# A change to a kernel

A Trainium2 kernel in raw Bass. Each change is traced through the code before it is run; then its result is given, and at the end why.

## The inputs

From the reference program:

~~~python
kernel_name = 'mk_conv_seq_d2_conv_nhwc512_r4_1bac5c'
~~~

The reference program's inputs, by name, type and shape:

~~~text
x: float32 [4, 16, 16, 128]
L0_conv_ln_g: float32 [128]
L0_conv_ln_b: float32 [128]
L0_conv_wq: float32 [128, 128]
L0_conv_bq: float32 [128]
L0_conv_wv: float32 [128, 128]
L0_conv_bv: float32 [128]
L0_conv_dw_w: float32 [128, 1, 7, 7]
L0_conv_dw_b: float32 [128]
L0_conv_pw_w: float32 [2, 128, 1, 1]
L0_conv_mq_w: float32 [128, 128]
L0_conv_mq_b: float32 [128]
L0_conv_mk_w: float32 [128, 128]
L0_conv_mk_b: float32 [128]
L0_conv_mv_w: float32 [128, 128]
L0_conv_mv_b: float32 [128]
L0_conv_mo_w: float32 [128, 128]
L0_conv_mo_b: float32 [128]
L0_conv_mlp_w: float32 [128, 128]
L0_conv_mlp_b: float32 [128]
L1_conv_gn_gamma: float32 [128]
L1_conv_gn_beta: float32 [128]
L1_conv_wq: float32 [128, 128]
L1_conv_bq: float32 [128]
L1_conv_wk: float32 [128, 128]
L1_conv_bk: float32 [128]
L1_conv_wv: float32 [128, 128]
L1_conv_bv: float32 [128]
L1_conv_wo: float32 [128, 128]
L1_conv_bo: float32 [128]
~~~

## The kernel

This version passes the check below. Parts that the changes do not touch are left out, as marked.

~~~python
from contextlib import ExitStack
import concourse.bass as bass
from concourse import mybir
from concourse.alu_op_type import AluOpType as ALU
F32 = mybir.dt.float32
BF16 = mybir.dt.bfloat16
ACT = mybir.ActivationFunctionType
AX = mybir.AxisListType
P = 128
B, H, W, C = 4, 16, 16, 128
HW = H * W
S = HW // P
T = B * S
NH = 8
HD = C // NH
G = 2
PAIRS = NH // 2
KS, R = 7, 2
OH, OW = H // R, W // R
PIX = OH * OW
VW = 2 * HD + 2
LN_EPS, GN_EPS = 1e-5, 1e-6
GROUP = C // 32
PHASES = R * R
BLK = C // PHASES
N_WARM = 8
# ... lines 27 to 32 left out
SHIFTS = sorted(((sy, sx) for sy in SHIFT_1D for sx in SHIFT_1D), key=lambda s: s != (0, 0))
WD_CHUNK = 4
PACKS = {
    "early": [("dw_q", len(SHIFTS) * PHASES), ("ln_g", 1), ("ln_b", 1), ("pw", 2), ("dw_b", 1), ("bq", 1), ("mq_b", 1), ("bv", 1),
              ("mk_b", 1), ("mv_b", 1), ("gn_gamma", 1), ("gn_beta", 1), ("bq1", 1), ("bk1", 1), ("bv1", 1), ("mlp_b", 1),
              ("ident32", BLK), ("ident", P), ("wq_conv", C)],
    "fold": [("wqT", C), ("mq_w", C), ("wvT", C), ("mk_w", C), ("mv_w", C)],
    "mid": [("mo_w", C), ("head_of", NH), ("ones_mask", 2), ("grid_x", G * PIX), ("grid_y", S * G * PIX)],
    "late": [("mlp_w", C), ("wv1T", C), ("wo1", C), ("wq1", C), ("wk1", C), ("group_mean", P), ("group_rest", P)],
}
ROWS = ["bq_conv", "ln_b", "mo_b", "bo1"]
# ... lines 44 to 49 left out
PLACE = {pack: columns(parts) for pack, parts in PACKS.items()}
def build(nc, x, early, fold, mid, late, rows, ln_rows, out):
    ctx = ExitStack()
    with ctx:
        def sb(name, shape, dt=F32):
            return ctx.enter_context(nc.sbuf_tensor(name, shape, dt))
        def sem(name):
            return ctx.enter_context(nc.semaphore(name))
        bank = [ctx.enter_context(nc.psum_tensor(f"bank{i}", [P, 512], F32)) for i in range(8)]
        x_hw = sb("x_hw", [P, T, C])
        x_st = sb("x_st", [P, B, S * C])
        packs = {n: sb(f"pack_{n}", [P, PLACE[n][1]]) for n in PACKS}
        row = sb("row", [1, len(ROWS) * C])
        gb = sb("gb", [P, 2 * C])
        ones_row = sb("ones_row", [1, P])
# ... lines 65 to 69 left out
        def w(name):
            for n, (at, _) in PLACE.items():
                if name in at:
                    return packs[n][:, at[name][0]:at[name][1]]
            raise KeyError(name)
        def r(name):
            i = ROWS.index(name)
            return row[:, i * C:(i + 1) * C]
# ... lines 78 to 88 left out
        m_kv = sb("m_kv", [P, 2 * C])
        w_vo = sb("w_vo", [P, C])
        cols = sb("cols", [P, 3])
        cols1 = sb("cols1", [P, 3])
# ... lines 93 to 97 left out
        out_bias = sb("out_bias", [P, C])
        x_res = sb("x_res", [P, T, C])
# ... lines 100 to 103 left out
        qh = sb("qh", [P, T * P])
        tanh = sb("tanh", [P, 2, 2, G * PIX])
# ... lines 106 to 111 left out
        bilin = sb("bilin", [P, 2, S, G * PIX])
        sampled = sb("sampled", [P, B, PIX])
        k_t = sb("k_t", [P, B, PIX])
        k_blk = sb("k_blk", [P, B, NH, PIX])
        v_blk = sb("v_blk", [P, B, PAIRS, VW])
        smax = sb("smax", [P, 2, NH])
        s_sub = sb("s_sub", [P, 2, NH, PIX])
        p_t = sb("p_t", [P, 2, PAIRS, P])
        recip = sb("recip", [P, 2, NH])
        att = sb("att", [P, 2, C])
        att_t = sb("att_t", [P, 2, P])
# ... lines 123 to 125 left out
        zve = sb("zve", [P, T])
# ... lines 127 to 168 left out
        def halves(h):
            return slice(4 * h, 4 * h + 4)
# ... lines 171 to 175 left out
            dst = bank[5][k * BLK:(k + 1) * BLK, 0:G * PIX].rearrange("p (yb x) -> p yb x", x=OW)[:, G * y0:G * y1, x0:x1_]
            return src, dst
        GN_SETS = [range(0, 2), range(2, 4)]
        def value_half(copy, eng, e, g, done):
            h = slice(e * PIX, (e + 1) * PIX)
            eng.wait_ge(s["v_mm"], g + 1)
            eng.wait_ge(s["vones_set"], 1)
            copy(v_blk[h, 2 * g:2 * g + 2, :, e * HD:(e + 1) * HD].rearrange("p b j d -> p (b j) d"),
                 bank[g][h, 0:G * PAIRS * HD].rearrange("p (n d) -> p n d", d=HD)).then_inc(done, 1)
        def query_image(b):
            at = HW if b == 1 else 0
            return bank[max(b - 1, 0)][:, at:at + HW]
        def probs_out(copy, eng, b, t):
            eng.wait_ge(s[f"p1t{t}_mm"], b + 1)
            if b >= 2:
# ... lines 191 to 194 left out
        def zt_bank(b):
            return bank[2 if b % 2 == 0 else 7]
# ... lines 197 to 217 left out
        def _(pool):
# ... lines 219 to 241 left out
            pool.tensor_copy(v_blk[:, :, :, 2 * HD:VW],
                             w("ones_mask").unsqueeze(1).unsqueeze(1).to_broadcast([P, B, PAIRS, 2])).then_inc(s["vones_set"], 1)
            norm_affine(1)
            pool.wait_ge(s["bilin_ok"], G)
            pool.wait_ge(s["msabias_ok"], 1)
            pool.wait_ge(s["xst_in"], 16)
            pool.tensor_tensor(x_res[:, :, :], x_st[:, :, :].rearrange("p b (s c) -> p (b s) c", s=S),
                               msa_bias[:, :].unsqueeze(1).to_broadcast([P, T, C]), ALU.add).then_inc(s["xres_ok"], 1)
            for b in range(G, B):
                pool.wait_ge(s["k_ok"], 1)
                pool.tensor_tensor(k_blk[:, b], k_t[:, b].unsqueeze(1).to_broadcast([P, NH, PIX]),
                                   w("head_of").unsqueeze(2).to_broadcast([P, NH, PIX]), ALU.mult).then_inc(s["kblk_p"], 1)
            pool.wait_ge(s["late_in"], 16)
            pool.tensor_scalar(mlp_wg[:, :], w("mlp_w"), w("ln_g"), None, ALU.mult).then_inc(s["mlpw_ok"], 1)
            def z_scale(b):
                pool.wait_ge(s["zve_ok"], b + 1)
                pool.tensor_tensor(zrs[:, 2 * b:2 * b + 2], zve[:, 2 * b:2 * b + 2], neg_half[:, 0:2], ALU.pow).then_inc(s["zrs_ok"], 1)
            def residual(b):
                pool.wait_ge(s["z_ok"], 2 * b + 2)
                pool.wait_ge(s["outbias_ok"], 1)
                pool.tensor_tensor(z_res[:, 2 * b:2 * b + 2, :], z[:, 2 * b:2 * b + 2, :],
# ... lines 263 to 268 left out
            pool.tensor_scalar(wq1g[:, :], w("wq1"), w("gn_gamma"), None, ALU.mult)
            pool.tensor_scalar(wk1g[:, :], w("wk1"), w("gn_gamma"), None, ALU.mult)
# ... lines 271 to 282 left out
        def _(act):
# ... lines 284 to 299 left out
            def gelu_half(g):
                act.wait_ge(s["conv_mm"], g + 1)
                act.activation(o_act[:, 2 * g:2 * g + 2].rearrange("c b y x -> c y b x"),
                               bank[5][:, 0:G * PIX].rearrange("c (y b x) -> c y b x", b=G, x=OW), ACT.Gelu, bias=w("dw_b")).then_inc(s["gelu_ok"], 1)
            def tanh_half(g):
                act.wait_ge(s["coord_mm"], g + 1)
                act.activation(tanh[:, g].rearrange("p d q -> p (d q)"), bank[1][:, 0:2 * G * PIX], ACT.Tanh).then_inc(s["tanh_ok"], 1)
            def hats_half(g):
                act.wait_ge(s["dy_ok"], g + 1)
                act.activation(abs_y[:, g], dist_y[:, g].rearrange("p s q -> p (s q)"), ACT.Abs).then_inc(s["ay_ok"], 1)
                act.wait_ge(s["ay_ok"], g + 1)
                act.activation(hat_y[:, g].rearrange("p s q -> p (s q)"), abs_y[:, g], ACT.Relu, scale=-1.0, bias=1.0).then_inc(s["hy_ok"], 1)
            phases_out(0)
            act.activation(scratch[:, 1:2], eps[:, :], ACT.Gelu)
# ... lines 314 to 331 left out
            act.wait_ge(s["msabias_mm"], 1)
            act.copy(msa_bias[:, :], bank[6][:, 0:C]).then_inc(s["msabias_ok"], 1)
            hats_half(1)
            def fold_out():
                act.wait_ge(s["fold1_mm"], 1)
                act.copy(w_vo[:, :], bank[7][:, 0:C]).then_inc(s["w_vo_ok"], 1)
                for j, name in enumerate(("bq1", "bk1", "mlp_b")):
                    act.activation(cols1[:, j:j + 1], bank[7][:, C + j:C + j + 1], ACT.Identity, bias=w(name)).then_inc(s["cols1_ok"], 1)
            def query_out():
                act.wait_ge(s["qh_mm"], 2)
                act.activation(qh[:, 512:1024], bank[7][:, :], ACT.Identity, bias=cols[:, 0:1]).then_inc(s["qh_ok"], 1)
            def key_out():
                act.wait_ge(s["k_mm"], 2)
                act.activation(k_t[:, G:B, :].rearrange("c b q -> c (b q)"), bank[2][:, 0:G * PIX], ACT.Identity,
                               bias=cols[:, 1:2]).then_inc(s["k_ok"], 1)
            def exp_tile(i):
                act.wait_ge(s["pt_mm"], i + 1)
                if i >= 2:
                    act.wait_ge(s["av_mm"], i - 1)
                act.activation(p_t[:, i % 2].rearrange("p j q -> p (j q)"), bank[5 + i % 2][:, :], ACT.Exp).then_inc(s["exp_ok"], 1)
            def att_tile(i):
                act.wait_ge(s["attt_mm"], i + 1)
                if i >= 2:
                    act.wait_ge(s["msa_mm"], i - 1)
                act.copy(att_t[:, i % 2], bank[0][:, 0:P]).then_inc(s["attt_ok"], 1)
            def zt_image(b):
                act.wait_ge(s["zt_mm"], b + 1)
                act.copy(z_t[:, 2 * b:2 * b + 2, :].rearrange("c s q -> c (s q)"), zt_bank(b)[:, 0:HW]).then_inc(s["zt_ok"], 1)
            def gelu_image(b):
                act.wait_ge(s["mlp_mm"], b + 1)
                act.activation(gel_t[:, b], bank[3 + b][:, 0:HW], ACT.Gelu, bias=cols1[:, 2:3]).then_inc(s["gel_ok"], 1)
            for i in range(T - 1):
                if i >= 2:
# ... lines 365 to 371 left out
                if i == 3:
                    fold_out()
            act.wait_ge(s["outbias_mm"], 1)
            act.copy(out_bias[:, :], bank[7][:, 0:C]).then_inc(s["outbias_ok"], 1)
            exp_tile(T - 1)
            att_tile(T - 3)
            zt_image(0)
# ... lines 379 to 415 left out
        def _(dve):
# ... lines 417 to 454 left out
            def rows_apart(g):
                dve.wait_ge(s["tanh_ok"], g + 1)
                dve.wait_ge(s["mid_in"], 16)
                dve.scalar_tensor_tensor(out=dist_y[:, g], in0=tanh[:, g, 1].unsqueeze(1).to_broadcast([P, S, G * PIX]), scalar=scale,
                                         in1=gy, op0=ALU.mult, op1=ALU.add).then_inc(s["dy_ok"], 1)
            def sample_weights(g):
                dve.scalar_tensor_tensor(out=dist_x[:, g], in0=tanh[:, g, 0], scalar=scale,
                                         in1=gx, op0=ALU.mult, op1=ALU.add).then_inc(s["dx_ok"], 1)
                dve.wait_ge(s["dx_ok"], g + 1)
                dve.tensor_scalar(falling_x[:, g], dist_x[:, g], -1.0, 1.0, ALU.mult, ALU.add).then_inc(s["fx_ok"], 1)
                dve.wait_ge(s["fx_ok"], g + 1)
                dve.scalar_tensor_tensor(out=hat_x[:, g], in0=dist_x[:, g], scalar=1.0,
                                         in1=falling_x[:, g], op0=ALU.add, op1=ALU.min).then_inc(s["hx_ok"], 1)
            def bilinear(g):
                dve.wait_ge(s["hx_ok"], g + 1)
                dve.wait_ge(s["hy_ok"], g + 1)
                dve.scalar_tensor_tensor(out=bilin[:, g], in0=hat_x[:, g].unsqueeze(1).to_broadcast([P, S, G * PIX]), scalar=0.0,
                                         in1=hat_y[:, g], op0=ALU.max, op1=ALU.mult).then_inc(s["bilin_ok"], 1)
            def sample_out(g):
                dve.wait_ge(s["interp_mm"], g + 1)
                dve.tensor_copy(sampled[:, 2 * g:2 * g + 2, :].rearrange("p b t -> p (b t)"), bank[g][:, 0:G * PIX]).then_inc(s["sampled_ok"], 1)
            rows_apart(0)
            sample_weights(0)
            bilinear(0)
            sample_out(0)
            dve.wait_ge(s["k_mm"], 1)
            dve.wait_ge(s["cols_ok"], 3)
            for b in range(G):
                dve.scalar_tensor_tensor(out=k_blk[:, b], in0=bank[2][:, b * PIX:(b + 1) * PIX].unsqueeze(1).to_broadcast([P, NH, PIX]),
                                         scalar=cols[:, 1:2], in1=w("head_of").unsqueeze(2).to_broadcast([P, NH, PIX]),
                                         op0=ALU.add, op1=ALU.mult).then_inc(s["kblk_ok"], 1)
            value_half(dve.tensor_copy, dve, 0, 0, s["v_even"])
            def scores(i):
                return bank[3 + i % 2][:, :].rearrange("p (h q) -> p h q", h=NH)
            def max_tile(i):
                dve.wait_ge(s["s_mm"], i + 1)
                dve.tensor_reduce(smax[:, i % 2], scores(i), AX.X, ALU.max).then_inc(s["smax_ok"], 1)
            def shift_tile(i):
                dve.wait_ge(s["smax_ok"], i + 1)
                if i >= 2:
                    dve.wait_ge(s["pt_mm"], i - 1)
                dve.tensor_tensor(s_sub[:, i % 2], scores(i), smax[:, i % 2].unsqueeze(2).to_broadcast([P, NH, PIX]),
                                  ALU.subtract).then_inc(s["ssub_ok"], 1)
            def av(i):
                return bank[5 + i % 2][:, 0:PAIRS * VW].rearrange("p (j d) -> p j d", d=VW)
            def recip_tile(i):
                dve.wait_ge(s["av_mm"], i + 1)
                dve.reciprocal(recip[:, i % 2].rearrange("p (j e) -> p j e", e=2), av(i)[:, :, 2 * HD:VW]).then_inc(s["recip_ok"], 1)
            def norm_tile(i):
                dve.wait_ge(s["recip_ok"], i + 1)
                if i >= 2:
                    dve.wait_ge(s["attt_mm"], i - 1)
                dve.tensor_tensor(att[:, i % 2].rearrange("p (j e d) -> p j e d", j=PAIRS, e=2),
                                  av(i)[:, :, 0:2 * HD].rearrange("p j (e d) -> p j e d", e=2),
                                  recip[:, i % 2].rearrange("p (j e) -> p j e", e=2).unsqueeze(3).to_broadcast([P, PAIRS, 2, HD]),
                                  ALU.mult).then_inc(s["att_ok"], 1)
            def z_tile(i):
                dve.wait_ge(s["msa_mm"], i + 1)
                dve.wait_ge(s["xres_ok"], 1)
                dve.tensor_tensor(z[:, i], bank[1][:, 0:C], x_res[:, i], ALU.add).then_inc(s["z_ok"], 1)
            def z_stats(i):
                dve.wait_ge(s["z_ok"], i + 1)
                dve.bn_stats(zst[:, i], z[:, i]).then_inc(s["zst_ok"], 1)
            def z_aggr(i):
                dve.wait_ge(s["zst_ok"], i + 1)
                dve.bn_aggr(zmv[:, i], zst[:, i]).then_inc(s["zmv_ok"], 1)
            def z_var(b):
                dve.wait_ge(s["zmv_ok"], 2 * b + 2)
                dve.tensor_scalar(zve[:, 2 * b:2 * b + 2], zmv[:, 2 * b:2 * b + 2, 1], LN_EPS, None, ALU.add).then_inc(s["zve_ok"], 1)
            def zhat_image(b):
                dve.wait_ge(s["zrs_ok"], b + 1)
                for i in (2 * b, 2 * b + 1):
                    dve.tensor_scalar(z_hat[:, i], z[:, i], zmv[:, i, 0:1], zrs[:, i:i + 1], ALU.subtract, ALU.mult).then_inc(s["zhat_ok"], 1)
# ... lines 528 to 530 left out
            def x1_residual(b):
                dve.wait_ge(s["gelt_mm"], b + 1)
                dve.wait_ge(s["zres_ok"], b + 1)
                dve.tensor_tensor(x1_res[:, 2 * b:2 * b + 2], bank[3 + b][:, HW:2 * HW].rearrange("p (s c) -> p s c", s=S),
                                  z_res[:, 2 * b:2 * b + 2], ALU.add).then_inc(s["x1res_ok"], 1)
            max_tile(0)
            shift_tile(0)
            rows_apart(1)
            for i in range(T - 1):
                max_tile(i + 1)
                if i >= 3:
                    z_stats(i - 3)
                shift_tile(i + 1)
# ... lines 544 to 546 left out
                    sample_out(1)
                if i >= 3:
                    z_aggr(i - 3)
                if i >= 1:
                    recip_tile(i - 1)
                if i >= 2:
                    z_tile(i - 2)
                if i >= 1:
                    norm_tile(i - 1)
                if i == 1:
                    value_half(dve.tensor_copy, dve, 0, 1, s["v_even"])
                if i >= 4 and i % 2 == 0:
# ... lines 559 to 592 left out
            def finish_tile(b, t):
                i = 2 * b + t
                dve.wait_ge(s["x1res_ok"], b + 1)
                dve.wait_ge(s["av1_mm"], i + 1 if b >= 2 else 2 * b + 2)
                dve.reciprocal(rec1[:, i:i + 1], av_bank(b, t)[:, t * HW + C:t * HW + C + 1]).then_inc(s["rec1_ok"], 1)
                dve.wait_ge(s["rec1_ok"], i + 1)
                dve.scalar_tensor_tensor(out=y[:, i], in0=av_bank(b, t)[:, t * HW:t * HW + C], scalar=rec1[:, i:i + 1], in1=x1_res[:, i],
                                         op0=ALU.mult, op1=ALU.add).then_inc(s["y_ok"], 1)
            def finish_image(b):
                for t in range(S):
                    finish_tile(b, t)
            z_stats(T - 4)
            zhat_image(1)
            recip_tile(T - 2)
            norm_tile(T - 2)
            z_aggr(T - 4)
            z_tile(T - 3)
            z_stats(T - 3)
            recip_tile(T - 1)
            norm_tile(T - 1)
            z_aggr(T - 3)
# ... lines 614 to 663 left out
        def _(pe):
            def mm(o, l, r_, start=True, stop=True, **k):
                return pe.matmul(o, l, r_, start=start, stop=stop, **k)
            def keep_warm(n, at=4):
                for _ in range(n):
                    mm(bank[at][:, :], warm[:, :], warm[:, :].unsqueeze(1).to_broadcast([P, 4, P]))
# ... lines 670 to 690 left out
            def conv_half(g, first, last):
                if first == 0:
                    pe.wait_ge(s["qph_a"], g + 1)
                    pe.wait_ge(s["qph_v"], g + 1)
                    if g == 1:
                        pe.wait_ge(s["gelu_ok"], 1)
                for n in range(first, last):
                    if g == 0 and (n == 0 or n % WD_CHUNK == 0):
                        pe.wait_ge(s["wd_ok"], n // WD_CHUNK + 1)
                    for k in range(PHASES):
                        src, dst = conv_views(n, g, k)
                        m = mm(dst, wd[:, n, k], src, start=(n == 0), stop=(n == len(SHIFTS) - 1), skip_group_check=True)
                if last == len(SHIFTS):
                    m.then_inc(s["conv_mm"], 1)
# ... lines 705 to 733 left out
            def query_half(h):
                pe.wait_ge(s["m_q_ok"], 1)
                pe.wait_ge(s["xln_ok"], h + 1)
                mm(bank[(4, 7)[h]][:, :], m_q[:, :], x_ln[:, halves(h), :].rearrange("p t c -> p (t c)")).then_inc(s["qh_mm"], 1)
            def coord_half(g):
                pe.wait_ge(s["gelu_ok"], g + 1)
                if g == 1:
                    pe.wait_ge(s["tanh_ok"], 1)
                for d in range(2):
                    m = mm(bank[1][:, d * G * PIX:(d + 1) * G * PIX], w("pw")[:, 1 - d:2 - d].to_broadcast([P, P]),
                           o_act[:, 2 * g:2 * g + 2].rearrange("c b y x -> c (b y x)"))
                m.then_inc(s["coord_mm"], 1)
            def residual_bias():
                pe.wait_ge(s["cols_ok"], 3)
                pe.wait_ge(s["mid_in"], 16)
                mm(bank[6][:, 0:C], cols[:, 2:3].to_broadcast([P, P]), w("mo_w"), stop=False)
                mm(bank[6][:, 0:C], ones_row[:, :], r("mo_b"), start=False).then_inc(s["msabias_mm"], 1)
            def fold_second():
                pe.wait_ge(s["late_in"], 16)
                pe.wait_ge(s["qh_ok"], 2)
                mm(bank[7][:, 0:C], w("wv1T"), w("wo1"))
                mm(bank[7][:, C:C + 1], w("wq1"), w("gn_beta"))
                mm(bank[7][:, C + 1:C + 2], w("wk1"), w("gn_beta"))
                mm(bank[7][:, C + 2:C + 3], w("mlp_w"), w("ln_b")).then_inc(s["fold1_mm"], 1)
            def sample_half(g):
                pe.wait_ge(s["bilin_ok"], g + 1)
                for b in range(G):
                    for t in range(S):
                        for e in range(2):
                            m = mm(bank[g][e * PIX:(e + 1) * PIX, b * PIX:(b + 1) * PIX], bilin[:, g, t, b * PIX:(b + 1) * PIX],
                                   x_hw[:, 2 * (G * g + b) + t].rearrange("p (t e) -> p t e", e=2)[:, :, e],
                                   start=(t == 0), stop=(t == S - 1))
                m.then_inc(s["interp_mm"], 1)
            def key_half(g):
                pe.wait_ge(s["sampled_ok"], g + 1)
                pe.wait_ge(s["m_kv_ok"], 1)
                if g == 1:
                    pe.wait_ge(s["kblk_ok"], G)
                mm(bank[2][:, 0:G * PIX], m_kv[:, 0:C], sampled[:, 2 * g:2 * g + 2, :].rearrange("p b t -> p (b t)")).then_inc(s["k_mm"], 1)
                for b in range(G):
                    for e in range(2):
                        m = mm(bank[g][e * PIX:(e + 1) * PIX, b * PIX:(b + 1) * PIX], sampled[:, G * g + b],
                               m_kv[:, C:2 * C].rearrange("p (j e d) -> p j e d", j=PAIRS, e=2)[:, :, e])
                m.then_inc(s["v_mm"], 1)
            def score_tile(i):
                b = i // S
                if b < G:
                    pe.wait_ge(s["kblk_ok"], b + 1)
                else:
                    pe.wait_ge(s["kblk_p"], b - G + 1)
                if i % 4 == 0:
                    pe.wait_ge(s["qh_ok"], i // 4 + 1)
                if i >= 2:
                    pe.wait_ge(s["ssub_ok"], i - 1)
                mm(bank[3 + i % 2][:, :], qh[:, i * P:(i + 1) * P], k_blk[:, b].rearrange("p h q -> p (h q)")).then_inc(s["s_mm"], 1)
            def transpose_scores(i):
                pe.wait_ge(s["ssub_ok"], i + 1)
                if i == 0:
                    pe.wait_ge(s["gelu_ok"], G)
                if i == 1:
                    pe.wait_ge(s["msabias_ok"], 1)
                if i >= 2:
                    pe.wait_ge(s["att_ok"], i - 1)
                for j in range(PAIRS):
                    m = pe.transpose(bank[5 + i % 2][:, j * P:(j + 1) * P],
                                     s_sub[:, i % 2, 2 * j:2 * j + 2].rearrange("p h q -> p (h q)"), w("ident"))
                m.then_inc(s["pt_mm"], 1)
            def value_tile(i):
                b = i // S
                pe.wait_ge(s["exp_ok"], i + 1)
                pe.wait_ge(s["v_even"], b // G + 1)
                pe.wait_ge(s["v_odd"], b // G + 1)
                for j in range(PAIRS):
                    m = mm(bank[5 + i % 2][:, j * VW:(j + 1) * VW], p_t[:, i % 2, j], v_blk[:, b, j])
                m.then_inc(s["av_mm"], 1)
            def att_transpose(i):
                pe.wait_ge(s["att_ok"], i + 1)
                if i >= 1:
                    pe.wait_ge(s["attt_ok"], i)
                pe.transpose(bank[0][:, 0:P], att[:, i % 2], w("ident")).then_inc(s["attt_mm"], 1)
            def out_project(i):
                pe.wait_ge(s["attt_ok"], i + 1)
                if i == 0:
                    pe.wait_ge(s["v_even"], G)
                    pe.wait_ge(s["v_odd"], G)
                if i >= 1:
                    pe.wait_ge(s["z_ok"], i)
                mm(bank[1][:, 0:C], att_t[:, i % 2], w("mo_w")).then_inc(s["msa_mm"], 1)
            def z_transpose(b):
                pe.wait_ge(s["z_ok"], 2 * b + 2)
                if b == 0:
                    pe.wait_ge(s["k_ok"], 1)
                elif b == 1:
                    pe.wait_ge(s["outbias_ok"], 1)
                else:
                    pe.wait_ge(s["x1t_ok"], b - 1)
                for t in range(S):
                    pe.transpose(zt_bank(b)[:, HW + t * P:HW + (t + 1) * P], z[:, 2 * b + t], w("ident"))
                pe.wait_ge(s["zhat_ok"], 2 * b + 2)
                for t in range(S):
                    m = pe.transpose(zt_bank(b)[:, t * P:(t + 1) * P], z_hat[:, 2 * b + t], w("ident"))
                m.then_inc(s["zt_mm"], 1)
            def mlp_image(b):
                pe.wait_ge(s["zt_ok"], b + 1)
                pe.wait_ge(s["mlpw_ok"], 1)
                if b < 2:
                    pe.wait_ge(s["ssub_ok"], T - 1 + b)
                else:
                    pe.wait_ge(s["att_ok"], T)
                mm(bank[3 + b][:, 0:HW], mlp_wg[:, :], z_t[:, 2 * b:2 * b + 2, :].rearrange("c s q -> c (s q)")).then_inc(s["mlp_mm"], 1)
            N = len(SHIFTS)
            conv_half(0, 0, 6)
# ... lines 846 to 854 left out
            conv_half(1, 8, N)
            score_tile(0)
            coord_half(1)
            score_tile(1)
            residual_bias()
            query_half(1)
            for i in range(T - 1):
                transpose_scores(i)
                if i >= 1:
                    value_tile(i - 1)
                if i >= 2:
                    out_project(i - 2)
                if i + 2 < T:
                    score_tile(i + 2)
                    if i >= 1:
                        att_transpose(i - 1)
                if i == 0:
                    sample_half(1)
                if i == 1:
# ... lines 874 to 876 left out
            def gelu_transpose(b):
                pe.wait_ge(s["gel_ok"], b + 1)
                for t in range(S):
                    m = pe.transpose(bank[3 + b][:, HW + t * P:HW + (t + 1) * P], gel_t[:, b, t * P:(t + 1) * P], w("ident"))
                m.then_inc(s["gelt_mm"], 1)
            def gn_mean(n):
                i = slice(GN_SETS[n].start, GN_SETS[n].stop)
                pe.wait_ge(s["gmv_ok"], i.stop)
                if n == 0:
                    pe.wait_ge(s["attt_ok"], T)
                else:
                    pe.wait_ge(s["gmean_ok"], n)
                mm(bank[0][:, i], w("group_rest"), gmv[:, i, 0]).then_inc(s["dev_mm"], 1)
            def gn_spread(n):
                i = slice(GN_SETS[n].start, GN_SETS[n].stop)
                variance = bank[0][:, B + i.start:B + i.stop]
                pe.wait_ge(s["dev2_ok"], i.stop)
                mm(variance, w("group_mean"), gmv[:, i, 1], stop=False)
                mm(variance, w("group_mean"), dev2[:, i], start=False)
                mm(bank[0][:, 2 * B + i.start:2 * B + i.stop], w("group_mean"), gmv[:, i, 0]).then_inc(s["gvar_mm"], 1)
# ... lines 897 to 937 left out
            def value_rows(b, t):
                pe.wait_ge(s["v1_ok"], b + 1)
                pe.wait_ge(s["v1ones_set"], 1)
                pe.wait_ge(s[f"p1t{t}_ok"], b + 1)
                if (b, t) == (0, 0):
                    pe.wait_ge(s["x1t_ok"], B)
                elif t == 0 and b < 3:
                    pe.wait_ge(s["y_ok"], 2 * b)
                elif b == 3:
                    pe.wait_ge(s["k1_ok"], 3 + t)
                elif b == 2:
                    pe.wait_ge(s["v1_ok"], B)
                for j in range(S):
                    m = mm(av_bank(b, t)[:, t * HW:t * HW + C + 1], p1_t[:, b % 2, t, j], v1[:, b, j], start=(j == 0), stop=(j == S - 1))
                m.then_inc(s["av1_mm"], 1)
            def value_image(b):
                for t in range(S):
                    value_rows(b, t)
            z_transpose(0)
            pe.wait_ge(s["w_vo_ok"], 1)
            pe.wait_ge(s["cols1_ok"], 3)
            mm(bank[7][:, 0:C], w("bv1").to_broadcast([P, P]), w("wo1"), stop=False)
            mm(bank[7][:, 0:C], w("gn_beta").to_broadcast([P, P]), w_vo[:, :], start=False, stop=False)
            mm(bank[7][:, 0:C], ones_row[:, :], r("bo1"), start=False).then_inc(s["outbias_mm"], 1)
            transpose_scores(T - 1)
            att_transpose(T - 3)
            value_tile(T - 2)
            out_project(T - 3)
            z_transpose(1)
            value_tile(T - 1)
            att_transpose(T - 2)
            mlp_image(0)
            mlp_image(1)
            out_project(T - 2)
            att_transpose(T - 1)
            keep_warm(2, 6)
            out_project(T - 1)
            gelu_transpose(0)
            gelu_transpose(1)
            keep_warm(2, 6)
            gn_mean(0)
            keep_warm(2, 6)
            gn_spread(0)
            z_transpose(2)
            z_transpose(3)
# ... lines 983 to 1010 left out
def kernel(**inputs):
# ... lines 1012 to 1018 left out
    const = {
        "ident": np.eye(P, dtype=f32),
        "ident32": (p[:, None] % BLK == np.arange(BLK)[None, :]).astype(f32),
        "head_of": (p[:, None] // HD == np.arange(NH)[None, :]).astype(f32),
        "ones_mask": (p[:, None] // PIX == np.arange(2)[None, :]).astype(f32),
        "group_rest": (np.eye(P) - (p[:, None] // GROUP == p[None, :] // GROUP) / GROUP).astype(f32),
        "group_mean": ((p[:, None] // GROUP == p[None, :] // GROUP) / GROUP).astype(f32),
# ... lines 1026 to 1028 left out
    const["grid_x"] = (np.tile(centre, G * OH)[None, :] - (p % W)[:, None]).astype(f32)
    const["grid_y"] = np.concatenate([np.tile(np.repeat(centre, OW), G)[None, :] - (t * (P // W) + p // W)[:, None]
# ... lines 1031 to 1061 left out
    args = [nc.dram_tensor(n, a.shape, mybir.dt.from_np(a.dtype), kind="ExternalInput").ap() for n, a in arrays.items()]
    out = nc.dram_tensor("out", (B, HW, C), F32, kind="ExternalOutput").ap()
# ... lines 1064 to 1067 left out
~~~

## The check

Each version is built for the chip and then run in the instruction-level simulator with its race detector on. The run must end, and the outputs must be finite and agree with the reference within bounds. A version can fail by a data race, a semaphore race, a deadlock, NaN or inf, wrong values, a read of memory that it has not written, or a refusal by the build. The simulator fills memory that was never written with NaN and refuses most reads of bytes that still belong to an earlier tile.

## Change 1, to the kernel above

~~~diff
--- before.py
+++ after.py
@@ -37,7 +37,7 @@
               ("mk_b", 1), ("mv_b", 1), ("gn_gamma", 1), ("gn_beta", 1), ("bq1", 1), ("bk1", 1), ("bv1", 1), ("mlp_b", 1),
               ("ident32", BLK), ("ident", P), ("wq_conv", C)],
     "fold": [("wqT", C), ("mq_w", C), ("wvT", C), ("mk_w", C), ("mv_w", C)],
-    "mid": [("mo_w", C), ("head_of", NH), ("ones_mask", 2), ("grid_x", G * PIX), ("grid_y", S * G * PIX)],
+    "mid": [("mo_w", C), ("head_of", 2), ("ones_mask", 2), ("grid_x", G * PIX), ("grid_y", S * G * PIX)],
     "late": [("mlp_w", C), ("wv1T", C), ("wo1", C), ("wq1", C), ("wk1", C), ("group_mean", P), ("group_rest", P)],
 }
 ROWS = ["bq_conv", "ln_b", "mo_b", "bo1"]
@@ -55,7 +55,9 @@
             return ctx.enter_context(nc.sbuf_tensor(name, shape, dt))
         def sem(name):
             return ctx.enter_context(nc.semaphore(name))
-        bank = [ctx.enter_context(nc.psum_tensor(f"bank{i}", [P, 512], F32)) for i in range(8)]
+        bank0 = ctx.enter_context(nc.psum_tensor("bank0", [P, 512], F32))
+        score = ctx.enter_context(nc.psum_tensor("score", [P, PAIRS, 512], F32))
+        bank = [bank0] + [score[:, j] for j in range(PAIRS)] + [ctx.enter_context(nc.psum_tensor(f"bank{i}", [P, 512], F32)) for i in range(5, 8)]
         x_hw = sb("x_hw", [P, T, C])
         x_st = sb("x_st", [P, B, S * C])
         packs = {n: sb(f"pack_{n}", [P, PLACE[n][1]]) for n in PACKS}
@@ -112,7 +114,7 @@
         bilin = sb("bilin", [P, 2, S, G * PIX])
         sampled = sb("sampled", [P, B, PIX])
         k_t = sb("k_t", [P, B, PIX])
-        k_blk = sb("k_blk", [P, B, NH, PIX])
+        k_blk = sb("k_blk", [P, 2, B, PIX])
         v_blk = sb("v_blk", [P, B, PAIRS, VW])
         smax = sb("smax", [P, 2, NH])
         s_sub = sb("s_sub", [P, 2, NH, PIX])
@@ -176,12 +178,15 @@
             dst = bank[5][k * BLK:(k + 1) * BLK, 0:G * PIX].rearrange("p (yb x) -> p yb x", x=OW)[:, G * y0:G * y1, x0:x1_]
             return src, dst
         GN_SETS = [range(0, 2), range(2, 4)]
+        def tile_bank(i):
+            return bank[5 + i % 3]
+        ATT_T, MSA = slice(HW, HW + P), slice(HW + P, HW + 2 * P)
         def value_half(copy, eng, e, g, done):
             h = slice(e * PIX, (e + 1) * PIX)
             eng.wait_ge(s["v_mm"], g + 1)
             eng.wait_ge(s["vones_set"], 1)
             copy(v_blk[h, 2 * g:2 * g + 2, :, e * HD:(e + 1) * HD].rearrange("p b j d -> p (b j) d"),
-                 bank[g][h, 0:G * PAIRS * HD].rearrange("p (n d) -> p n d", d=HD)).then_inc(done, 1)
+                 bank[0][h, 0:G * PAIRS * HD].rearrange("p (n d) -> p n d", d=HD)).then_inc(done, 1)
         def query_image(b):
             at = HW if b == 1 else 0
             return bank[max(b - 1, 0)][:, at:at + HW]
@@ -247,10 +252,9 @@
             pool.wait_ge(s["xst_in"], 16)
             pool.tensor_tensor(x_res[:, :, :], x_st[:, :, :].rearrange("p b (s c) -> p (b s) c", s=S),
                                msa_bias[:, :].unsqueeze(1).to_broadcast([P, T, C]), ALU.add).then_inc(s["xres_ok"], 1)
-            for b in range(G, B):
-                pool.wait_ge(s["k_ok"], 1)
-                pool.tensor_tensor(k_blk[:, b], k_t[:, b].unsqueeze(1).to_broadcast([P, NH, PIX]),
-                                   w("head_of").unsqueeze(2).to_broadcast([P, NH, PIX]), ALU.mult).then_inc(s["kblk_p"], 1)
+            pool.wait_ge(s["k_ok"], 1)
+            pool.tensor_tensor(k_blk[:, :, G:B].rearrange("p e b q -> p e (b q)"), k_t[:, G:B].rearrange("p b q -> p (b q)").unsqueeze(1).to_broadcast([P, 2, G * PIX]),
+                               w("head_of").unsqueeze(2).to_broadcast([P, 2, G * PIX]), ALU.mult).then_inc(s["kblk_p"], 1)
             pool.wait_ge(s["late_in"], 16)
             pool.tensor_scalar(mlp_wg[:, :], w("mlp_w"), w("ln_g"), None, ALU.mult).then_inc(s["mlpw_ok"], 1)
             def z_scale(b):
@@ -303,7 +307,7 @@
                                bank[5][:, 0:G * PIX].rearrange("c (y b x) -> c y b x", b=G, x=OW), ACT.Gelu, bias=w("dw_b")).then_inc(s["gelu_ok"], 1)
             def tanh_half(g):
                 act.wait_ge(s["coord_mm"], g + 1)
-                act.activation(tanh[:, g].rearrange("p d q -> p (d q)"), bank[1][:, 0:2 * G * PIX], ACT.Tanh).then_inc(s["tanh_ok"], 1)
+                act.activation(tanh[:, g].rearrange("p d q -> p (d q)"), bank[(1, 0)[g]][:, 0:2 * G * PIX], ACT.Tanh).then_inc(s["tanh_ok"], 1)
             def hats_half(g):
                 act.wait_ge(s["dy_ok"], g + 1)
                 act.activation(abs_y[:, g], dist_y[:, g].rearrange("p s q -> p (s q)"), ACT.Abs).then_inc(s["ay_ok"], 1)
@@ -334,26 +338,26 @@
             hats_half(1)
             def fold_out():
                 act.wait_ge(s["fold1_mm"], 1)
-                act.copy(w_vo[:, :], bank[7][:, 0:C]).then_inc(s["w_vo_ok"], 1)
+                act.copy(w_vo[:, :], bank[0][:, 0:C]).then_inc(s["w_vo_ok"], 1)
                 for j, name in enumerate(("bq1", "bk1", "mlp_b")):
-                    act.activation(cols1[:, j:j + 1], bank[7][:, C + j:C + j + 1], ACT.Identity, bias=w(name)).then_inc(s["cols1_ok"], 1)
+                    act.activation(cols1[:, j:j + 1], bank[0][:, C + j:C + j + 1], ACT.Identity, bias=w(name)).then_inc(s["cols1_ok"], 1)
             def query_out():
                 act.wait_ge(s["qh_mm"], 2)
                 act.activation(qh[:, 512:1024], bank[7][:, :], ACT.Identity, bias=cols[:, 0:1]).then_inc(s["qh_ok"], 1)
             def key_out():
                 act.wait_ge(s["k_mm"], 2)
-                act.activation(k_t[:, G:B, :].rearrange("c b q -> c (b q)"), bank[2][:, 0:G * PIX], ACT.Identity,
+                act.activation(k_t[:, G:B, :].rearrange("c b q -> c (b q)"), bank[7][:, 0:G * PIX], ACT.Identity,
                                bias=cols[:, 1:2]).then_inc(s["k_ok"], 1)
             def exp_tile(i):
                 act.wait_ge(s["pt_mm"], i + 1)
                 if i >= 2:
                     act.wait_ge(s["av_mm"], i - 1)
-                act.activation(p_t[:, i % 2].rearrange("p j q -> p (j q)"), bank[5 + i % 2][:, :], ACT.Exp).then_inc(s["exp_ok"], 1)
+                act.activation(p_t[:, i % 2].rearrange("p j q -> p (j q)"), tile_bank(i)[:, :], ACT.Exp).then_inc(s["exp_ok"], 1)
             def att_tile(i):
                 act.wait_ge(s["attt_mm"], i + 1)
                 if i >= 2:
                     act.wait_ge(s["msa_mm"], i - 1)
-                act.copy(att_t[:, i % 2], bank[0][:, 0:P]).then_inc(s["attt_ok"], 1)
+                act.copy(att_t[:, i % 2], tile_bank(i)[:, ATT_T]).then_inc(s["attt_ok"], 1)
             def zt_image(b):
                 act.wait_ge(s["zt_mm"], b + 1)
                 act.copy(z_t[:, 2 * b:2 * b + 2, :].rearrange("c s q -> c (s q)"), zt_bank(b)[:, 0:HW]).then_inc(s["zt_ok"], 1)
@@ -372,7 +376,7 @@
                 if i == 3:
                     fold_out()
             act.wait_ge(s["outbias_mm"], 1)
-            act.copy(out_bias[:, :], bank[7][:, 0:C]).then_inc(s["outbias_ok"], 1)
+            act.copy(out_bias[:, :], bank[0][:, 0:C]).then_inc(s["outbias_ok"], 1)
             exp_tile(T - 1)
             att_tile(T - 3)
             zt_image(0)
@@ -472,31 +476,31 @@
                                          in1=hat_y[:, g], op0=ALU.max, op1=ALU.mult).then_inc(s["bilin_ok"], 1)
             def sample_out(g):
                 dve.wait_ge(s["interp_mm"], g + 1)
-                dve.tensor_copy(sampled[:, 2 * g:2 * g + 2, :].rearrange("p b t -> p (b t)"), bank[g][:, 0:G * PIX]).then_inc(s["sampled_ok"], 1)
+                dve.tensor_copy(sampled[:, 2 * g:2 * g + 2, :].rearrange("p b t -> p (b t)"), bank[0][:, 0:G * PIX]).then_inc(s["sampled_ok"], 1)
             rows_apart(0)
             sample_weights(0)
             bilinear(0)
             sample_out(0)
             dve.wait_ge(s["k_mm"], 1)
             dve.wait_ge(s["cols_ok"], 3)
-            for b in range(G):
-                dve.scalar_tensor_tensor(out=k_blk[:, b], in0=bank[2][:, b * PIX:(b + 1) * PIX].unsqueeze(1).to_broadcast([P, NH, PIX]),
-                                         scalar=cols[:, 1:2], in1=w("head_of").unsqueeze(2).to_broadcast([P, NH, PIX]),
-                                         op0=ALU.add, op1=ALU.mult).then_inc(s["kblk_ok"], 1)
+            dve.scalar_tensor_tensor(out=k_blk[:, :, 0:G].rearrange("p e b q -> p e (b q)"),
+                                     in0=bank[7][:, 0:G * PIX].unsqueeze(1).to_broadcast([P, 2, G * PIX]),
+                                     scalar=cols[:, 1:2], in1=w("head_of").unsqueeze(2).to_broadcast([P, 2, G * PIX]),
+                                     op0=ALU.add, op1=ALU.mult).then_inc(s["kblk_ok"], 1)
             value_half(dve.tensor_copy, dve, 0, 0, s["v_even"])
-            def scores(i):
-                return bank[3 + i % 2][:, :].rearrange("p (h q) -> p h q", h=NH)
+            scores = score[:, :, 0:2 * PIX].rearrange("p j (e q) -> p j e q", q=PIX)
             def max_tile(i):
-                dve.wait_ge(s["s_mm"], i + 1)
-                dve.tensor_reduce(smax[:, i % 2], scores(i), AX.X, ALU.max).then_inc(s["smax_ok"], 1)
+                dve.wait_ge(s["s_mm"], PAIRS * (i + 1))
+                dve.tensor_reduce(smax[:, i % 2].rearrange("p (j e) -> p j e", e=2), scores, AX.X, ALU.max).then_inc(s["smax_ok"], 1)
             def shift_tile(i):
                 dve.wait_ge(s["smax_ok"], i + 1)
                 if i >= 2:
                     dve.wait_ge(s["pt_mm"], i - 1)
-                dve.tensor_tensor(s_sub[:, i % 2], scores(i), smax[:, i % 2].unsqueeze(2).to_broadcast([P, NH, PIX]),
+                dve.tensor_tensor(s_sub[:, i % 2].rearrange("p (j e) q -> p j e q", e=2), scores,
+                                  smax[:, i % 2].rearrange("p (j e) -> p j e", e=2).unsqueeze(3).to_broadcast([P, PAIRS, 2, PIX]),
                                   ALU.subtract).then_inc(s["ssub_ok"], 1)
             def av(i):
-                return bank[5 + i % 2][:, 0:PAIRS * VW].rearrange("p (j d) -> p j d", d=VW)
+                return tile_bank(i)[:, 0:PAIRS * VW].rearrange("p (j d) -> p j d", d=VW)
             def recip_tile(i):
                 dve.wait_ge(s["av_mm"], i + 1)
                 dve.reciprocal(recip[:, i % 2].rearrange("p (j e) -> p j e", e=2), av(i)[:, :, 2 * HD:VW]).then_inc(s["recip_ok"], 1)
@@ -511,7 +515,7 @@
             def z_tile(i):
                 dve.wait_ge(s["msa_mm"], i + 1)
                 dve.wait_ge(s["xres_ok"], 1)
-                dve.tensor_tensor(z[:, i], bank[1][:, 0:C], x_res[:, i], ALU.add).then_inc(s["z_ok"], 1)
+                dve.tensor_tensor(z[:, i], tile_bank(i)[:, MSA], x_res[:, i], ALU.add).then_inc(s["z_ok"], 1)
             def z_stats(i):
                 dve.wait_ge(s["z_ok"], i + 1)
                 dve.bn_stats(zst[:, i], z[:, i]).then_inc(s["zst_ok"], 1)
@@ -537,6 +541,11 @@
             shift_tile(0)
             rows_apart(1)
             for i in range(T - 1):
+                if i >= 2:
+                    recip_tile(i - 2)
+                    norm_tile(i - 2)
+                if i >= 3:
+                    z_tile(i - 3)
                 max_tile(i + 1)
                 if i >= 3:
                     z_stats(i - 3)
@@ -547,12 +556,6 @@
                     sample_out(1)
                 if i >= 3:
                     z_aggr(i - 3)
-                if i >= 1:
-                    recip_tile(i - 1)
-                if i >= 2:
-                    z_tile(i - 2)
-                if i >= 1:
-                    norm_tile(i - 1)
                 if i == 1:
                     value_half(dve.tensor_copy, dve, 0, 1, s["v_even"])
                 if i >= 4 and i % 2 == 0:
@@ -601,12 +604,16 @@
             def finish_image(b):
                 for t in range(S):
                     finish_tile(b, t)
+            recip_tile(T - 3)
+            norm_tile(T - 3)
+            z_tile(T - 4)
             z_stats(T - 4)
-            zhat_image(1)
+            z_aggr(T - 4)
+            z_var(1)
             recip_tile(T - 2)
             norm_tile(T - 2)
-            z_aggr(T - 4)
             z_tile(T - 3)
+            zhat_image(1)
             z_stats(T - 3)
             recip_tile(T - 1)
             norm_tile(T - 1)
@@ -734,13 +741,16 @@
             def query_half(h):
                 pe.wait_ge(s["m_q_ok"], 1)
                 pe.wait_ge(s["xln_ok"], h + 1)
+                if h == 1:
+                    pe.wait_ge(s["kblk_ok"], 1)
                 mm(bank[(4, 7)[h]][:, :], m_q[:, :], x_ln[:, halves(h), :].rearrange("p t c -> p (t c)")).then_inc(s["qh_mm"], 1)
             def coord_half(g):
                 pe.wait_ge(s["gelu_ok"], g + 1)
                 if g == 1:
-                    pe.wait_ge(s["tanh_ok"], 1)
+                    pe.wait_ge(s["v_even"], 1)
+                    pe.wait_ge(s["v_odd"], 1)
                 for d in range(2):
-                    m = mm(bank[1][:, d * G * PIX:(d + 1) * G * PIX], w("pw")[:, 1 - d:2 - d].to_broadcast([P, P]),
+                    m = mm(bank[(1, 0)[g]][:, d * G * PIX:(d + 1) * G * PIX], w("pw")[:, 1 - d:2 - d].to_broadcast([P, P]),
                            o_act[:, 2 * g:2 * g + 2].rearrange("c b y x -> c (b y x)"))
                 m.then_inc(s["coord_mm"], 1)
             def residual_bias():
@@ -750,17 +760,18 @@
                 mm(bank[6][:, 0:C], ones_row[:, :], r("mo_b"), start=False).then_inc(s["msabias_mm"], 1)
             def fold_second():
                 pe.wait_ge(s["late_in"], 16)
-                pe.wait_ge(s["qh_ok"], 2)
-                mm(bank[7][:, 0:C], w("wv1T"), w("wo1"))
-                mm(bank[7][:, C:C + 1], w("wq1"), w("gn_beta"))
-                mm(bank[7][:, C + 1:C + 2], w("wk1"), w("gn_beta"))
-                mm(bank[7][:, C + 2:C + 3], w("mlp_w"), w("ln_b")).then_inc(s["fold1_mm"], 1)
+                pe.wait_ge(s["v_even"], G)
+                pe.wait_ge(s["v_odd"], G)
+                mm(bank[0][:, 0:C], w("wv1T"), w("wo1"))
+                mm(bank[0][:, C:C + 1], w("wq1"), w("gn_beta"))
+                mm(bank[0][:, C + 1:C + 2], w("wk1"), w("gn_beta"))
+                mm(bank[0][:, C + 2:C + 3], w("mlp_w"), w("ln_b")).then_inc(s["fold1_mm"], 1)
             def sample_half(g):
                 pe.wait_ge(s["bilin_ok"], g + 1)
                 for b in range(G):
                     for t in range(S):
                         for e in range(2):
-                            m = mm(bank[g][e * PIX:(e + 1) * PIX, b * PIX:(b + 1) * PIX], bilin[:, g, t, b * PIX:(b + 1) * PIX],
+                            m = mm(bank[0][e * PIX:(e + 1) * PIX, b * PIX:(b + 1) * PIX], bilin[:, g, t, b * PIX:(b + 1) * PIX],
                                    x_hw[:, 2 * (G * g + b) + t].rearrange("p (t e) -> p t e", e=2)[:, :, e],
                                    start=(t == 0), stop=(t == S - 1))
                 m.then_inc(s["interp_mm"], 1)
@@ -768,34 +779,36 @@
                 pe.wait_ge(s["sampled_ok"], g + 1)
                 pe.wait_ge(s["m_kv_ok"], 1)
                 if g == 1:
-                    pe.wait_ge(s["kblk_ok"], G)
-                mm(bank[2][:, 0:G * PIX], m_kv[:, 0:C], sampled[:, 2 * g:2 * g + 2, :].rearrange("p b t -> p (b t)")).then_inc(s["k_mm"], 1)
+                    pe.wait_ge(s["qh_ok"], 2)
+                mm(bank[7][:, 0:G * PIX], m_kv[:, 0:C], sampled[:, 2 * g:2 * g + 2, :].rearrange("p b t -> p (b t)")).then_inc(s["k_mm"], 1)
                 for b in range(G):
                     for e in range(2):
-                        m = mm(bank[g][e * PIX:(e + 1) * PIX, b * PIX:(b + 1) * PIX], sampled[:, G * g + b],
+                        m = mm(bank[0][e * PIX:(e + 1) * PIX, b * PIX:(b + 1) * PIX], sampled[:, G * g + b],
                                m_kv[:, C:2 * C].rearrange("p (j e d) -> p j e d", j=PAIRS, e=2)[:, :, e])
                 m.then_inc(s["v_mm"], 1)
             def score_tile(i):
                 b = i // S
-                if b < G:
-                    pe.wait_ge(s["kblk_ok"], b + 1)
-                else:
-                    pe.wait_ge(s["kblk_p"], b - G + 1)
+                pe.wait_ge(s["kblk_ok" if b < G else "kblk_p"], 1)
                 if i % 4 == 0:
                     pe.wait_ge(s["qh_ok"], i // 4 + 1)
-                if i >= 2:
-                    pe.wait_ge(s["ssub_ok"], i - 1)
-                mm(bank[3 + i % 2][:, :], qh[:, i * P:(i + 1) * P], k_blk[:, b].rearrange("p h q -> p (h q)")).then_inc(s["s_mm"], 1)
+                if i >= 1:
+                    pe.wait_ge(s["ssub_ok"], i)
+                for j in range(PAIRS):
+                    h = slice(j * 2 * HD, (j + 1) * 2 * HD)
+                    mm(bank[1 + j][:, 0:2 * PIX], qh[h, i * P:(i + 1) * P], k_blk[h, :, b],
+                       tile_position=(j * 2 * HD, 0)).then_inc(s["s_mm"], 1)
             def transpose_scores(i):
                 pe.wait_ge(s["ssub_ok"], i + 1)
                 if i == 0:
                     pe.wait_ge(s["gelu_ok"], G)
                 if i == 1:
                     pe.wait_ge(s["msabias_ok"], 1)
-                if i >= 2:
-                    pe.wait_ge(s["att_ok"], i - 1)
+                if i == 2:
+                    pe.wait_ge(s["k_ok"], 1)
+                if i >= 3:
+                    pe.wait_ge(s["z_ok"], i - 2)
                 for j in range(PAIRS):
-                    m = pe.transpose(bank[5 + i % 2][:, j * P:(j + 1) * P],
+                    m = pe.transpose(tile_bank(i)[:, j * P:(j + 1) * P],
                                      s_sub[:, i % 2, 2 * j:2 * j + 2].rearrange("p h q -> p (h q)"), w("ident"))
                 m.then_inc(s["pt_mm"], 1)
             def value_tile(i):
@@ -804,27 +817,20 @@
                 pe.wait_ge(s["v_even"], b // G + 1)
                 pe.wait_ge(s["v_odd"], b // G + 1)
                 for j in range(PAIRS):
-                    m = mm(bank[5 + i % 2][:, j * VW:(j + 1) * VW], p_t[:, i % 2, j], v_blk[:, b, j])
+                    m = mm(tile_bank(i)[:, j * VW:(j + 1) * VW], p_t[:, i % 2, j], v_blk[:, b, j])
                 m.then_inc(s["av_mm"], 1)
             def att_transpose(i):
                 pe.wait_ge(s["att_ok"], i + 1)
-                if i >= 1:
-                    pe.wait_ge(s["attt_ok"], i)
-                pe.transpose(bank[0][:, 0:P], att[:, i % 2], w("ident")).then_inc(s["attt_mm"], 1)
+                pe.transpose(tile_bank(i)[:, ATT_T], att[:, i % 2], w("ident")).then_inc(s["attt_mm"], 1)
             def out_project(i):
                 pe.wait_ge(s["attt_ok"], i + 1)
-                if i == 0:
-                    pe.wait_ge(s["v_even"], G)
-                    pe.wait_ge(s["v_odd"], G)
-                if i >= 1:
-                    pe.wait_ge(s["z_ok"], i)
-                mm(bank[1][:, 0:C], att_t[:, i % 2], w("mo_w")).then_inc(s["msa_mm"], 1)
+                mm(tile_bank(i)[:, MSA], att_t[:, i % 2], w("mo_w")).then_inc(s["msa_mm"], 1)
             def z_transpose(b):
                 pe.wait_ge(s["z_ok"], 2 * b + 2)
                 if b == 0:
-                    pe.wait_ge(s["k_ok"], 1)
+                    pe.wait_ge(s["ssub_ok"], T)
                 elif b == 1:
-                    pe.wait_ge(s["outbias_ok"], 1)
+                    pe.wait_ge(s["z_ok"], 3 * S)
                 else:
                     pe.wait_ge(s["x1t_ok"], b - 1)
                 for t in range(S):
@@ -837,9 +843,9 @@
                 pe.wait_ge(s["zt_ok"], b + 1)
                 pe.wait_ge(s["mlpw_ok"], 1)
                 if b < 2:
-                    pe.wait_ge(s["ssub_ok"], T - 1 + b)
+                    pe.wait_ge(s["ssub_ok"], T)
                 else:
-                    pe.wait_ge(s["att_ok"], T)
+                    pe.wait_ge(s["z_ok"], T - 3 + b)
                 mm(bank[3 + b][:, 0:HW], mlp_wg[:, :], z_t[:, 2 * b:2 * b + 2, :].rearrange("c s q -> c (s q)")).then_inc(s["mlp_mm"], 1)
             N = len(SHIFTS)
             conv_half(0, 0, 6)
@@ -855,19 +861,17 @@
             conv_half(1, 8, N)
             score_tile(0)
             coord_half(1)
-            score_tile(1)
             residual_bias()
             query_half(1)
             for i in range(T - 1):
+                score_tile(i + 1)
                 transpose_scores(i)
+                if i >= 2:
+                    att_transpose(i - 2)
                 if i >= 1:
                     value_tile(i - 1)
                 if i >= 2:
                     out_project(i - 2)
-                if i + 2 < T:
-                    score_tile(i + 2)
-                    if i >= 1:
-                        att_transpose(i - 1)
                 if i == 0:
                     sample_half(1)
                 if i == 1:
@@ -883,7 +887,7 @@
                 i = slice(GN_SETS[n].start, GN_SETS[n].stop)
                 pe.wait_ge(s["gmv_ok"], i.stop)
                 if n == 0:
-                    pe.wait_ge(s["attt_ok"], T)
+                    pe.wait_ge(s["outbias_ok"], 1)
                 else:
                     pe.wait_ge(s["gmean_ok"], n)
                 mm(bank[0][:, i], w("group_rest"), gmv[:, i, 0]).then_inc(s["dev_mm"], 1)
@@ -953,30 +957,30 @@
             def value_image(b):
                 for t in range(S):
                     value_rows(b, t)
-            z_transpose(0)
             pe.wait_ge(s["w_vo_ok"], 1)
             pe.wait_ge(s["cols1_ok"], 3)
-            mm(bank[7][:, 0:C], w("bv1").to_broadcast([P, P]), w("wo1"), stop=False)
-            mm(bank[7][:, 0:C], w("gn_beta").to_broadcast([P, P]), w_vo[:, :], start=False, stop=False)
-            mm(bank[7][:, 0:C], ones_row[:, :], r("bo1"), start=False).then_inc(s["outbias_mm"], 1)
+            mm(bank[0][:, 0:C], w("bv1").to_broadcast([P, P]), w("wo1"), stop=False)
+            mm(bank[0][:, 0:C], w("gn_beta").to_broadcast([P, P]), w_vo[:, :], start=False, stop=False)
+            mm(bank[0][:, 0:C], ones_row[:, :], r("bo1"), start=False).then_inc(s["outbias_mm"], 1)
             transpose_scores(T - 1)
             att_transpose(T - 3)
             value_tile(T - 2)
             out_project(T - 3)
+            z_transpose(0)
+            value_tile(T - 1)
             z_transpose(1)
-            value_tile(T - 1)
             att_transpose(T - 2)
             mlp_image(0)
             mlp_image(1)
             out_project(T - 2)
             att_transpose(T - 1)
-            keep_warm(2, 6)
+            keep_warm(2, 1)
             out_project(T - 1)
             gelu_transpose(0)
             gelu_transpose(1)
-            keep_warm(2, 6)
+            keep_warm(2, 1)
             gn_mean(0)
-            keep_warm(2, 6)
+            keep_warm(2, 1)
             gn_spread(0)
             z_transpose(2)
             z_transpose(3)
@@ -1019,7 +1023,7 @@
     const = {
         "ident": np.eye(P, dtype=f32),
         "ident32": (p[:, None] % BLK == np.arange(BLK)[None, :]).astype(f32),
-        "head_of": (p[:, None] // HD == np.arange(NH)[None, :]).astype(f32),
+        "head_of": (p[:, None] // HD % 2 == np.arange(2)[None, :]).astype(f32),
         "ones_mask": (p[:, None] // PIX == np.arange(2)[None, :]).astype(f32),
         "group_rest": (np.eye(P) - (p[:, None] // GROUP == p[None, :] // GROUP) / GROUP).astype(f32),
         "group_mean": ((p[:, None] // GROUP == p[None, :] // GROUP) / GROUP).astype(f32),
~~~

### Trace

1. The diff, hunk by hunk.
- `head_of` in "mid" shrinks from NH to 2 columns.
- Banks 1..4 become slices of one `score` tensor `[P, 4, 512]`.
- `k_blk` becomes `[P, 2, B, PIX]`.
- `tile_bank(i)` is bank 5+i%3, with ATT_T at columns 256:384 and MSA at 384:512. `value_half` reads bank 0.
- Pool issues one `kblk_p` product.
- `tanh_half(1)` reads bank 0. `fold_out` and `out_bias` read bank 0, and `key_out` reads bank 7. `exp_tile` and `att_tile` read `tile_bank`.
- DVE: `sample_out` reads bank 0. There is one `kblk_ok`, and `s_mm` is counted in fours. `z_tile` reads `tile_bank(i)[:, MSA]`.
- DVE loop: recip, norm and z_tile move to the top with lags 2, 2 and 3. After the loop, recip/norm(5) and z_tile(4) are added, z_aggr(4) moves up, `z_var(1)` is added, and zhat_image(1) moves down.
- PE: banks and waits change in query, coord, fold, sample, key, score, transpose, value, att, out, z_transpose, mlp and gn_mean, and in the out-bias matmuls. The loop is reordered, the tail is reordered, and keep_warm uses bank 1.
- The `head_of` constant becomes head parity.

2. Scores. For j=3, `qh[96:128, ...]` and `k_blk[96:128, :, b]` have K=32 and the output is `bank[4][:, 0:128]`. `tile_position=(96, 0)` matches the start partitions. Do different row tiles share a bank? No: `bank[1 + j]` gives each its own. Partition p belongs to head p//16, so pair j holds heads 2j and 2j+1. The mask `p // HD % 2` separates them, so the values agree with the old block form. `s_mm` reaches 4, 8, ..., 32, and `max_tile(i)` waits for `PAIRS * (i + 1)`, which closes this.

3. First use of the banks. Score_tile(0) writes bank 1 after `kblk_ok` 1, which follows k_mm, sampled, bilinear and tanh_half(0)'s read. Bank 4 is covered by `qh_ok` 1 as far as printed. Query_half(1) overwrites bank 7 only after `pe.wait_ge(s["kblk_ok"], 1)`. Key_half(1) waits for `qh_ok` 2, and transpose_scores(2) for `k_ok` 1. Earlier users of banks 2 and 3 are left out.

4. Bank 0. Coord_half(1) waits for both value halves of set 0. Sample_half(1) waits for `bilin_ok` 2, which descends from tanh_half(1). Fold_second waits for v_even and v_odd at 2. The out-bias matmuls wait for `w_vo_ok` and `cols1_ok` 3, and gn_mean(0) waits for `outbias_ok`. These close; the callers of the odd value halves are not printed.

5. Does the loop deadlock? Middle trip i=3:
- PE runs score_tile(4) (needs ssub_ok 4, from DVE trip 2), transpose_scores(3) (needs z_ok 1), att_transpose(1), value_tile(2), out_project(1).
- DVE runs recip(1) (av_mm 2, from PE trip 2), norm(1), z_tile(0) (msa_mm 1, from PE trip 2), then max_tile(4) (s_mm 20).

First trip: score_tile(1) needs ssub_ok 1, issued before the DVE loop. Last trip i=6: transpose_scores(6) needs z_ok 4, which is z_tile(3) on DVE trip 6, fed by out_project(3) on PE trip 5. No cycle appears.

6. Tile banks. Tile 0 uses bank 5, and tile 3 reuses it. `pe.wait_ge(s["z_ok"], i - 2)` gives z_ok 1 for i=3, so tile 0's last reader is finished. Inside one bank, norm precedes att_transpose through `att_ok`, and ACT's copy precedes out_project through `attt_ok`. At the tail, bank 7's last tile is 5 and z_transpose(1) waits for z_ok 6. Mlp_image(2) in bank 5 waits for z_ok 7, and mlp_image(3) in bank 6 for z_ok 8. Both fit.

7. PE tail. z_transpose(1) needs z_tile(5), fed by out_project(5), which is issued earlier. DVE first needs av_mm 7 from value_tile(6), also earlier. Keep_warm in bank 1 comes after mlp_image's ssub_ok 8 wait.

8. The added `z_var(1)`: was it missing before? In the old tail, `zhat_image(1)` waits for `zrs_ok` 2. That comes from Pool's `z_scale(1)`, which waits for `zve_ok` 2. The only printed producer of `zve_ok` is `z_var`, with one increment per call. The old tail had only `z_stats(T - 4)` before `zhat_image(1)`, with no `z_var`. Since the old version ran, it must already have called z_var(0) and z_var(1) in unchanged, left-out DVE lines. `z_var(1)` waits for zmv_ok 4, reached by z_aggr(3) on loop trip i=6. The branch `if i >= 4 and i % 2 == 0:` right after fits calls at i=4 and i=6; its body is left out.

9. Could the diff have removed that call? The hunk `-547,12 +556,6` ends with an offset of -3 relative to its start shift of +9, which is +3 in all. The next hunk, `-601` to `+604`, also has +3. No removed line contains `z_var`, so the earlier call stays and the tail makes a second z_var(1).

10. Consequences, with numbers. The first z_var(1) brings `zve_ok` to 2, and Pool may run z_scale(1), reading `zve[:, 2:4]`. DVE goes on to recip(5), norm(5), z_tile(4), z_stats(4), z_aggr(4) and then the second z_var(1), writing `zve[:, 2:4]` again. Does DVE wait for Pool's read? The waits in between are av_mm, recip_ok, attt_mm, msa_mm, xres_ok 1, z_ok, zst_ok and zmv_ok. None carries z_scale(1)'s completion; `zrs_ok` 2 is waited only in the later zhat_image(1). Pool's read and DVE's rewrite have no ordering.

11. The count also slips: the second call raises `zve_ok` to 3. Pool's z_scale(2) waits for `b + 1` = 3, so it may read `zve[:, 4:6]` before z_var(2) writes it. Those bytes are unwritten, and that read also races with z_var(2)'s write. Pool's calls to z_scale are left out, but `zrs_ok` is needed for every image.

12. Weighing. The PSUM redesign closes at the printed places. The duplicated `z_var(1)` is the fault, derived from the old version's own need for `zve_ok` 2. The earliest conflict is the rewrite of `zve[:, 2:4]` against Pool's z_scale(1) read, followed by the premature z_scale(2) read. The race detector is expected to report a data race. The residual doubt is the unseen loop body.

Verdict before the run: it fails with a data race (chance of passing: 14 in 100).

### Result

The version failed with a data race.

~~~text
RaceCondition: Single-core race (core 0)
WRITE(zve) without proper synchronization with prior op READ(zve) which is Pool instruction #29, but this WRITE is only synchronized with Pool instructions through #25.
Prior Instruction I-115 :  PL TensorTensor wait:S[zve_ok]>=2 out=[dt.float32@zrs_set+2:[[8, 128], [1, 2]]] in=[dt.float32@zve_set+2:[[8, 128], [1, 2]], dt.float32@neg_half_set:[[4, 128], [1, 2]]] op=AluOpType.pow  update:S[zrs_ok]++1
Current Instruction I-501 : DVE TensorScalarPtr wait:S[zmv_ok]>=4 out=[dt.float32@zve_set+2:[[8, 128], [1, 2]]] in=[dt.float32@zmv_set+5:[[16, 128], [2, 2]], 0.00001] op0=AluOpType.add reverse0=False op1=AluOpType.bypass reverse1=False apply_transpose=False is_tensor_scalar_addr=False is_scalar_tensor_tensor=False is_tensor_tensor_scan=False negate_second_output=False  update:S[zve_ok]++1
~~~

## Trying a fix

Steps 8 to 10 found this. I-115 is Pool's `z_scale(1)`, waiting for `zve_ok` 2 and reading `zve` from column 2. I-501, waiting for `zmv_ok` 4, is the tail's added `z_var(1)`, synchronized only through Pool #25, not #29. The repair drops that repeat.

~~~diff
--- before.py
+++ after.py
@@ -610,5 +610,4 @@
             z_stats(T - 4)
             z_aggr(T - 4)
-            z_var(1)
             recip_tile(T - 2)
             norm_tile(T - 2)
~~~

Without the repeat, `zve[:, 2:4]` is written once, before Pool reads it, and `zve_ok` reaches 3 only with the likely later `z_var(2)`. The message's wait for `zve_ok` 2 already fits an earlier `z_var(1)`, so `zhat_image(1)` still gets `zrs_ok` 2. No new wait or space is added. The risk is a later fault that the race hid, in the left-out readers of banks 0 to 2. Chance of passing: 86 in 100.

The patched version passed the check.

The run confirms that one surplus call was the fault and that no later fault stood behind it in the simulator; the patched version was not run on a chip. The patch cures the fault, adds no wait, and gives up nothing of the PSUM redesign. The printed lines show no other place to mend. That the earlier `z_var(1)` and the later `z_var(2)` stand in left-out lines was inferred, and the pass fits it.

## Why change 1 failed

The rule is that a write must be ordered after another engine's earlier read of the same bytes. The race message applies it, and the Trainium skill's architecture overview says that the engines run in parallel and synchronize only through semaphores. A wait by DVE on a count that DVE itself raises tells DVE nothing new about Pool.

Before the change, one `z_var` call per image protected these lines: Pool's read followed the only write of its columns.

On a chip the rewrite stores the same values, since `zmv[:, 2:4]` has not changed. The surplus increment does the harm: `zve_ok` reaches 3 before `z_var(2)`, so `z_scale(2)` may read `zve[:, 4:6]` too early. That is likely harm, not run, and Pool's call order is left out.

The trace in hindsight. The forecast was right. Steps 8 to 10 decided it: the old need for `zve_ok` 2 implied an earlier call, no removed line held it, and no DVE wait before the second call covered Pool's read.

Step 9 is false in "an offset of -3": the hunk goes from 12 lines to 6, which is -6, and 9 - 6 = 3. Its conclusion of +3 stands.

The place of the earlier call, in the loop branch at i=4 and i=6, was a guess from left-out lines. Steps 3 and 4 also rested on left-out lines, for banks 2 and 3 and the odd value halves. The patched version's pass supports the PSUM redesign in the simulator. Step 11's early `z_scale(2)` was never shown by a run; its source, the surplus increment, is gone from the patched version.

To carry over. When a reordering adds a call to a helper that writes a buffer and increments a semaphore, count every call per index across loop and tail. A second call can rewrite bytes another engine is still reading and release later waits one step early.
